# A change to a kernel

A Trainium2 kernel in Tile for eight cores. Each change is traced through the code before it is run; then its result is given, and at the end why.

## The reference

~~~python
import numpy as np
import jax
import jax.numpy as jnp
def _softmax(x, axis=-1):
    return jax.nn.softmax(x, axis=axis)
def _gelu(x):
    return jax.nn.gelu(x, approximate=True)
def _silu(x):
    return jax.nn.silu(x)
def _sigmoid(x):
    return jax.nn.sigmoid(x)
def _layernorm(x, axis=-1, eps=1e-05):
    m = jnp.mean(x, axis=axis, keepdims=True)
    v = jnp.var(x, axis=axis, keepdims=True)
    return (x - m) / jnp.sqrt(v + eps)
def _scatter_add(tgt, idx, src, axis=0):
    return tgt.at[idx].add(src)
def _segment_sum(src, seg, n):
    return jax.ops.segment_sum(src, seg, n)
kernel_name = 'mk_seq_preln_d1_jaxref_r4_89ed1e'
def setup_float32(seed: int=0):
    np.random.seed(seed)
    _w = jnp.asarray
    def _L0_attn_setup():
        import jax, jax.numpy as jnp
        import numpy as np
        ALPHA = 1.2
        A = 1.0
        BANDWIDTH = 1.0
        D_INTRINSIC = 2
        SPHERE_RADIUS = 1.0
        NUM_HEADS = 16
        HIDDEN = 256
        HEAD_DIM = HIDDEN // NUM_HEADS
        EPS = 1e-07
        def _l2norm(t):
            n = jnp.sqrt(jnp.sum(t * t, axis=-1, keepdims=True))
            return t / jnp.maximum(n, 1e-12)
        key = jax.random.key(0)
        k1, k2, k3, k4, k5 = jax.random.split(key, 5)
        B, S = (2, 512)
        scale = 0.02
        return {'x': jax.random.normal(k1, (B, S, HIDDEN), dtype=jnp.float32), 'w_qkv': jax.random.normal(k2, (3 * HIDDEN, HIDDEN), dtype=jnp.float32) * scale, 'b_qkv': jnp.zeros((3 * HIDDEN,), dtype=jnp.float32), 'w_out': jax.random.normal(k3, (HIDDEN, HIDDEN), dtype=jnp.float32) * scale, 'b_out': jnp.zeros((HIDDEN,), dtype=jnp.float32)}
    _L0_attn_in = _L0_attn_setup()
    def _L0_ffn_setup():
        import jax, jax.numpy as jnp
        import numpy as np
        TOP_K = 2
        key = jax.random.key(0)
        ks = jax.random.split(key, 8)
        B, S, D = (2, 512, 256)
        N_r, N_s = (16, 2)
        u = jax.random.normal(ks[0], (B, S, D), dtype=jnp.float32)
        centroids = jax.random.normal(ks[1], (N_r, D), dtype=jnp.float32)
        expert_biases = jnp.zeros((N_r,), dtype=jnp.float32)
        Wr = jax.random.normal(ks[2], (N_r, D, D), dtype=jnp.float32) * (1.0 / np.sqrt(D))
        br = jax.random.normal(ks[3], (N_r, D), dtype=jnp.float32) * 0.01
        Ws = jax.random.normal(ks[4], (N_s, D, D), dtype=jnp.float32) * (1.0 / np.sqrt(D))
        bs = jax.random.normal(ks[5], (N_s, D), dtype=jnp.float32) * 0.01
        return {'u': u, 'centroids': centroids, 'expert_biases': expert_biases, 'Wr': Wr, 'br': br, 'Ws': Ws, 'bs': bs}
    _L0_ffn_in = _L0_ffn_setup()
    _d = {'L0_attn_x': _L0_attn_in['x'], 'L0_attn_w_qkv': _L0_attn_in['w_qkv'], 'L0_attn_b_qkv': _L0_attn_in['b_qkv'], 'L0_attn_w_out': _L0_attn_in['w_out'], 'L0_attn_b_out': _L0_attn_in['b_out'], 'L0_ffn_centroids': _L0_ffn_in['centroids'], 'L0_ffn_expert_biases': _L0_ffn_in['expert_biases'], 'L0_ffn_Wr': _L0_ffn_in['Wr'], 'L0_ffn_br': _L0_ffn_in['br'], 'L0_ffn_Ws': _L0_ffn_in['Ws'], 'L0_ffn_bs': _L0_ffn_in['bs']}
    _x0 = _d['L0_attn_x']
    _d['L0_attn_x'] = jax.random.normal(jax.random.fold_in(jax.random.key(0), 1), (2, 2048, 256), dtype=_x0.dtype)
    del _x0
    return _d
def reference_float32(L0_attn_x, L0_attn_w_qkv, L0_attn_b_qkv, L0_attn_w_out, L0_attn_b_out, L0_ffn_centroids, L0_ffn_expert_biases, L0_ffn_Wr, L0_ffn_br, L0_ffn_Ws, L0_ffn_bs):
    def _L0_attn_ref(x, w_qkv, b_qkv, w_out, b_out):
        import jax, jax.numpy as jnp
        import numpy as np
        ALPHA = 1.2
        A = 1.0
        BANDWIDTH = 1.0
        D_INTRINSIC = 2
        SPHERE_RADIUS = 1.0
        NUM_HEADS = 16
        HIDDEN = 256
        HEAD_DIM = HIDDEN // NUM_HEADS
        EPS = 1e-07
        def _l2norm(t):
            n = jnp.sqrt(jnp.sum(t * t, axis=-1, keepdims=True))
            return t / jnp.maximum(n, 1e-12)
        B, S, H = x.shape
        qkv = x @ w_qkv.T + b_qkv
        q, k, v = jnp.split(qkv, 3, axis=-1)
        to_heads = lambda t: t.reshape(B, S, NUM_HEADS, HEAD_DIM).transpose(0, 2, 1, 3)
        q = _l2norm(to_heads(q))
        k = _l2norm(to_heads(k))
        v = to_heads(v)
        cos = jnp.einsum('bhsd,bhtd->bhst', q, k)
        g_dist = jnp.arccos(jnp.clip(cos, -1.0 + EPS, 1.0 - EPS)) * SPHERE_RADIUS
        attn_score = (1.0 + g_dist / BANDWIDTH ** 0.5) ** (-D_INTRINSIC - ALPHA)
        n_r = jnp.sum(attn_score, axis=-1)
        n_c = jnp.sum(attn_score, axis=-2)
        k_tilde = (n_r ** (-A))[..., :, None] * attn_score * (n_c ** (-A))[..., None, :]
        probs = k_tilde / jnp.maximum(jnp.sum(k_tilde, axis=-1, keepdims=True), 1e-12)
        out = jnp.einsum('bhst,bhtd->bhsd', probs, v)
        out = out.transpose(0, 2, 1, 3).reshape(B, S, H)
        return out @ w_out.T + b_out
    def _L0_ffn_ref(u, centroids, expert_biases, Wr, br, Ws, bs):
        import jax, jax.numpy as jnp
        import numpy as np
        TOP_K = 2
        N_r = centroids.shape[0]
        N_s = Ws.shape[0]
        raw_scores = jnp.einsum('bsd,ed->bse', u, centroids)
        s = jax.nn.softmax(raw_scores + expert_biases, axis=-1)
        topk_vals, topk_idx = jax.lax.top_k(s, TOP_K)
        g_topk = jnp.sum(jax.nn.one_hot(topk_idx, N_r, dtype=s.dtype) * topk_vals[..., None], axis=-2)
        xe = jnp.einsum('bsd,eod->bseo', u, Wr) + br
        routed = jnp.einsum('bse,bseo->bso', g_topk, xe)
        shared = (jnp.einsum('bsd,eod->bso', u, Ws) + jnp.sum(bs, axis=0)) / N_s
        return u + routed + shared
    x = L0_attn_x
    x = x + _L0_attn_ref(_layernorm(x, axis=-1), L0_attn_w_qkv, L0_attn_b_qkv, L0_attn_w_out, L0_attn_b_out)
    x = x + _L0_ffn_ref(_layernorm(x, axis=-1), L0_ffn_centroids, L0_ffn_expert_biases, L0_ffn_Wr, L0_ffn_br, L0_ffn_Ws, L0_ffn_bs)
    return x
_drawn_inputs = setup_float32
def setup_float32(seed=0):
    import zlib
    import numpy as np
    out = dict(_drawn_inputs(seed))
    spreads = {'L0_attn_b_qkv': (0.0, 0.1),
     'L0_attn_b_out': (0.0, 0.1),
     'L0_ffn_expert_biases': (0.0, 0.8)}
    factors = {'L0_attn_w_qkv': 8.0, 'L0_ffn_br': 8.0, 'L0_ffn_bs': 8.0}
    for name, (base, spread) in spreads.items():
        noise = np.random.default_rng([zlib.crc32(name.encode()), seed]).standard_normal(out[name].shape)
        drawn = base * np.exp(spread * noise) if base else spread * noise
        out[name] = jnp.asarray(drawn.astype(out[name].dtype))
    for name, factor in factors.items():
        out[name] = (out[name] * factor).astype(out[name].dtype)
    return out
def setup_inputs():
    return {k: jnp.asarray(v).astype(jnp.bfloat16) for k, v in setup_float32(0).items()}
def reference(**inputs):
    out = reference_float32(**{k: v.astype(jnp.float32) for k, v in inputs.items()})
    return jax.tree.map(lambda v: v.astype(jnp.bfloat16), out)
~~~

## The kernel

This version passes the check below. Parts that the changes do not touch are left out, as marked.

~~~python
import contextlib
import concourse.bass as bass
from concourse import mybir
from concourse.masks import make_identity
AF = mybir.ActivationFunctionType
ALU = mybir.AluOpType
AX = mybir.AxisListType
F32 = mybir.dt.float32
BF = mybir.dt.bfloat16
W0, W1, WS, WK = 0.28515625, -0.07795442226014163, -0.35251475566331525, 0.016096759107270136
W4, W8, W16 = 0.310546875, 0.365234375, 0.10107421875
AY = 1.045
EPS_C = 2.0e-5
NH = 4
NT = 16
S = 2048
D = 256
def input_shard_spec():
    return {"L0_attn_x": ("core_a", None, None)}
def kernel(tc, ins, outs):
    nc = tc.nc
    x_d = ins["L0_attn_x"]
# ... lines 23 to 35 left out
    ):
# ... lines 37 to 41 left out
        att = contextlib.ExitStack()
        wk = att.enter_context(tc.sbuf_pool(name="work", bufs=2))
        p1s = contextlib.ExitStack()
        pro = p1s.enter_context(tc.sbuf_pool(name="pro", bufs=1))
        ET = mybir.EngineType
        man = contextlib.ExitStack()
        man.enter_context(tc.manual_schedule(engines={ET.PE, ET.Activation, ET.DVE, ET.Pool}))
        x_sb = pro.tile([128, 16, 256], BF, name="x_sb")
        xv = x_d[0].rearrange("(j p) d -> p j d", p=128)
        wq = pro.tile([64, 3, 256], BF, name="wq")
        nc.sync.dma_start(out=wq[:], in_=wqkv_d.rearrange("(a r) d -> r a d", a=3)[bass.ds(g * 64, 64), :, :])
        for q in range(4):
            (nc.scalar if q < 2 else nc.sync).dma_start(out=x_sb[:, q * 4:(q + 1) * 4, :], in_=xv[:, q * 4:(q + 1) * 4, :])
        bq = cp.tile([128, 3, 64], BF, name="bq")
        nc.sync.dma_start(out=bq[:], in_=bqkv_d.rearrange("(a r) -> a r", a=3)[:, bass.ds(g * 64, 64)].partition_broadcast(128))
        xTd = pro.tile([128, 2, 1024], BF, name="xTd")
        nc.sync.dma_start_transpose(out=xTd[:], in_=x_d[0][1024:2048, :])
        ebb = cp.tile([128, 16], BF, name="ebb")
        nc.sync.dma_start(out=ebb[:], in_=eb_d[:].partition_broadcast(128))
        brt = cp.tile([18, 256], BF, name="brt")
        nc.sync.dma_start(out=brt[0:16, :], in_=br_d[:, :])
        nc.sync.dma_start(out=brt[16:18, :], in_=bs_d[:, :])
        bot = cp.tile([1, 256], BF, name="bot")
        nc.sync.dma_start(out=bot[:], in_=bo_d[:].unsqueeze(0))
        xo = cp.tile([128, 4, 256], BF, name="xo")
        nc.sync.dma_start(
            out=xo[:], in_=x_d[0][bass.ds(g * 512, 512), :].rearrange("(i p) d -> p i d", p=128))
        ident = cp.tile([128, 128], BF, name="ident")
        make_identity(nc, ident[:])
        cmat = pro.tile([128, 2, 256], BF, name="cmat")
        nc.gpsimd.memset(cmat[:], -1.0 / 256)
        identf = cp.tile([128, 128], F32, name="identf")
        make_identity(nc, identf[:])
        epst = cp.tile([128, 2], F32, name="epst")
        nc.vector.memset(epst[:], 1e-5)
        AS, AK = WS * WS / 2, WK * WK / 2
        COEF = (-1.0, 1.0, W4, W8, W16)
        im0 = wk.tile([128, NT, 3, 64], BF, name="qkimg0", bufs=1)
        im1 = wk.tile([128, NT, 2, 64], BF, name="qkimg", bufs=1)
        for im, eng in ((im0, nc.vector), (im1, nc.gpsimd)):
            eng.memset(im[:, :, :, 49:64], 0.0)
            eng.memset(im[:, :, :, 16:17], 1.0)
            eng.memset(im[:, :, 1, 16:17], 0.0)
            eng.memset(im[:, :, 0, 49:50], W0 / W1)
            eng.memset(im[:, :, 1, 49:50], 1.0)
        idw = cp.tile([128, 3, 128], BF, name="idw")
        for i, w in enumerate((W4, W8, W16)):
            nc.gpsimd.tensor_scalar(out=idw[:, i, :], in0=ident[:], scalar1=w, scalar2=0.0, op0=ALU.mult, op1=ALU.add)
        for kd in range(2):
            nc.vector.tensor_scalar(out=cmat[:, kd, kd * 128:(kd + 1) * 128], in0=ident[:], scalar1=-1.0 / 256, scalar2=None, op0=ALU.add)
        one = cp.tile([128, 1], BF, name="one")
        nc.vector.memset(one[:], 1.0)
        sgn = cp.tile([128, 4], F32, name="sgn")
        nc.vector.memset(sgn[:], 1.0)
        nc.vector.memset(sgn[:, 0:2], -1.0)
        sel2 = cp.tile([128, 2, 128], BF, name="sel2")
        nc.gpsimd.memset(sel2[:], 0.0)
        for r in range(2):
            for c in range(2):
                nc.gpsimd.tensor_copy(sel2[64 * c:64 * c + 64, r, 64 * r:64 * r + 64], ident[64 * c:64 * c + 64, 64 * c:64 * c + 64])
        accs = []
        for i in range(6):
            accs.append(cp.tile([128, 4], F32, name=f"acc{i}"))
        vb = wk.tile([128, NH, NT, 5, 17], BF, name="vb", bufs=1)
        vps = []
        for i in range(2):
            vp = wk.tile([128, NT, 5, 32], BF, name=f"vp{i}", bufs=1)
            nc.gpsimd.memset(vp[:, :, :, 18:32], 0.0)
            vps.append(vp)
        for m, w in enumerate(COEF):
            nc.gpsimd.memset(vb[:, :, :, m, 16:17], w)
            for i in range(2):
                nc.gpsimd.memset(vps[i][:, :, m, 17:18], w)
        nc.scalar.activation(out=epst[0:1, 1:2], in_=epst[0:1, 0:1], func=AF.Sqrt)
        st = pro.tile([128, 16, 6], F32, name="st")
        mv = pro.tile([128, 16, 2], F32, name="mv")
        xT = pro.tile([128, 8, 2, 128], BF, name="xT")
        def xt(j, kd):
            return xT[:, j, kd, :] if j < 8 else xTd[:, kd, (j - 8) * 128:(j - 7) * 128]
        def x_t(q):
            px = I_px[q] = pc.tile([128, 1024], BF, name="px", tag="c")
            for jj in range(4):
                for kd in range(2):
                    o0 = (jj * 2 + kd) * 128
                    nc.tensor.transpose(px[:, o0:o0 + 128], x_sb[:, q * 4 + jj, kd * 128:(kd + 1) * 128], ident[:])
        def x_e(q):
            (nc.scalar.copy if q == 0 else nc.vector.tensor_copy)(xT[:, q * 4:(q + 1) * 4, :, :].rearrange("p j k t -> p (j k t)"), I_px[q][:])
        I_px = {}
        def x_stat(*js):
            for j in js:
                nc.vector.bn_stats(st[:, j, :], x_sb[:, j, :])
        def x_aggr(*js):
            for j in js:
                nc.vector.bn_aggr(mv[:, j, :], st[:, j, :])
        def x_stat_act(j):
            xj = pro.tile([128, 256], BF, name="xj", bufs=2)
            nc.scalar.activation(out=xj[:], in_=x_sb[:, j, :], func=AF.Copy, scale=-1.0 / 4096, accum_out=mv[:, j, 0:1])
            xj2 = pro.tile([128, 256], BF, name="xj2", bufs=2)
            nc.scalar.activation(out=xj2[:], in_=x_sb[:, j, :], func=AF.Square, scale=1.0 / 16, bias=mv[:, j, 0:1],
                                 accum_out=mv[:, j, 1:2])
        wraw = pro.tile([128, 2, 192], BF, name="wraw")
        wqT0 = pro.tile([128, 2, 2, 16], BF, name="wqT0")
        wqTr = pro.tile([128, 2, 160], BF, name="wqTr")
# ... lines 145 to 148 left out
        pw = pav.tile([128, 1024], BF, name="pw", tag="av")
# ... lines 150 to 157 left out
        pwc = pnc.tile([128, 1024], F32, name="pwc", tag="pn")
# ... lines 159 to 168 left out
        pq0 = pm_.tile([128, 512], F32, name="pq0", tag="m")
        def qk0(q):
            for j in range(q * 4, q * 4 + 4):
                for kd in range(2):
                    nc.tensor.matmul(pq0[:, j * 32:(j + 1) * 32], xt(j, kd),
                                     wqT0[:, kd, :, :].rearrange("p a c -> p (a c)"), start=(kd == 0), stop=(kd == 1))
        rstd = pro.tile([128, 16], F32, name="rstd")
        q0f = wk.tile([128, NT, 2, 16], F32, name="q0f", bufs=1)
        qkr = wk.tile([128, NT, 160], F32, name="qkr", bufs=1)
        HD = [dict() for _ in range(NH)]
        lo, hi = slice(0, NT // 2), slice(NT // 2, NT)
        def inv_std(js):
            nc.scalar.activation(out=rstd[:, js], in_=mv[:, js, 1], func=AF.Sqrt, bias=epst[:, 0:1])
        def inv_std_r(js):
            nc.vector.reciprocal(rstd[:, js], rstd[:, js])
        def q0_m(js):
            nc.vector.tensor_tensor(out=q0f[:, js, :, :], in0=pq0[:].rearrange("p (j a d) -> p j a d", j=NT, a=2)[:, js, :, :],
                                    in1=rstd[:, js].unsqueeze(2).unsqueeze(3).to_broadcast([128, NT // 2, 2, 16]), op=ALU.mult)
        def q0_a(js):
            (nc.vector if js is lo else nc.gpsimd).tensor_tensor(
                out=q0f[:, js, :, :], in0=q0f[:, js, :, :],
                in1=bq[:, 0:2, 0:16].unsqueeze(1).to_broadcast([128, NT // 2, 2, 16]), op=ALU.add)
        GR = ((0, 1, 2, 3, 4, 5), (6, 7, 15), (9, 10, 11, 12, 13, 14))
        def rest_cols(t, j):
            n = GR[t].index(j)
            return n // 3 * 512 + n % 3 * 160
        def rest_mm(t, js=None, ps=None):
            if ps is None:
                ps = pnc.tile([128, 1024], F32, name="pqr", tag="pn") if t != 1 else pav.tile([128, 512], F32, name="pqr", tag="av")
            for j in js or GR[t]:
                rest_one(ps, rest_cols(t, j), j)
            return ps
        def rest_one(ps, o0, j):
            for kd in range(2):
                nc.tensor.matmul(ps[:, o0:o0 + 160], xt(j, kd), wqTr[:, kd, :], start=(kd == 0), stop=(kd == 1))
        def rest_ev1(ps, o0, j):
            nc.scalar.activation(out=qkr[:, j, :], in_=ps[:, o0:o0 + 160], func=AF.Copy, scale=rstd[:, j:j + 1])
        def rest_ev(t, ps, *js):
            for j in js:
                rest_ev1(ps, rest_cols(t, j), j)
        def rest_dve(t, ps, j, n):
            o0 = rest_cols(t, j)
            nc.vector.tensor_tensor(out=qkr[:, j:j + n, :], in0=ps[:, o0:o0 + 160 * n].rearrange("p (j c) -> p j c", j=n),
                                    in1=rstd[:, j:j + n].unsqueeze(2).to_broadcast([128, n, 160]), op=ALU.mult)
        def qk_src(h):
            if h == 0:
                return q0f[:]
            return qkr[:, :, 0:96].rearrange("p j (a h d) -> p j a h d", a=2, h=3)[:, :, :, h - 1, :]
        ALL = slice(0, NT)
        def norm_a(h, js=ALL):
            if js.start == 0:
                HD[h]["sq"] = wk.tile([128, NT, 2, 16], F32, name="sq", bufs=1)
            t = qk_src(h)[:, js, :, :]
            if h == 0 and js.start > 0:
                nc.scalar.activation(out=HD[h]["sq"][:, js, :, :], in_=t, func=AF.Square)
                return
            (nc.vector if h == 0 else nc.gpsimd).tensor_tensor(out=HD[h]["sq"][:, js, :, :], in0=t, in1=t, op=ALU.mult)
        def norm_b(h, js):
            if js.start == 0:
                HD[h]["n2"] = wk.tile([128, NT, 2], F32, name="n2", bufs=1)
            n2 = HD[h]["n2"]
            nc.vector.tensor_reduce(out=n2[:, js, :], in_=HD[h]["sq"][:, js, :, :], axis=AX.X, op=ALU.add)
            if h == 0 or js.stop == NT:
                ms = js if h == 0 else ALL
                nc.vector.tensor_scalar(out=n2[:, ms, :], in0=n2[:, ms, :], scalar1=1e-24, scalar2=None, op0=ALU.max)
        def norm_c(h, js=ALL):
            n2 = HD[h]["n2"][:, js, :]
            nc.scalar.activation(out=n2, in_=n2, func=AF.Sqrt)
        def prep_r(h, js=ALL):
            n2 = HD[h]["n2"][:, js, :]
            nc.vector.reciprocal(n2, n2)
        def prep_a(h, js):
            H = HD[h]
            if js.start == 0:
                H["qn"] = wk.tile([128, NT, 2, 16], F32, name="qn", bufs=1)
            nj = js.stop - js.start
            nc.vector.tensor_tensor(out=H["qn"][:, js, :, :], in0=qk_src(h)[:, js, :, :],
                                    in1=H["n2"][:, js, :].unsqueeze(3).to_broadcast([128, nj, 2, 16]), op=ALU.mult)
        def v_terms(h, ms):
            for m in ms:
                nc.gpsimd.tensor_scalar(out=vb[:, h, :, m, 0:16], in0=qkr[:, :, 96 + h * 16:112 + h * 16],
                                        scalar1=COEF[m], scalar2=0.0, op0=ALU.mult, op1=ALU.add)
        snd = cp.tile([128, 8, 4, NH, 16], BF, name="snd")
        rcv = cp.tile([128, 8, 4, NH, 16], BF, name="rcv")
        def prep_b(h, js=ALL):
            (nc.vector if h == 0 else nc.gpsimd).tensor_copy((im1 if h else im0)[:, js, 0:2, 0:16], HD[h]["qn"][:, js, :, :])
        def prep_c(h, a, js=ALL):
            im = im1 if h else im0
            lo = (33, 17)[a]
            nc.vector.tensor_tensor(out=im[:, js, a, lo:lo + 16], in0=HD[h]["qn"][:, js, a, :], in1=im[:, js, a, 0:16], op=ALU.subtract)
        def prep_d(h, js=ALL):
            im = im1 if h else im0
            cpy = nc.gpsimd.tensor_copy if h else nc.vector.tensor_copy if js.start else nc.scalar.copy
            cpy(im[:, js, 0, 17:33], im[:, js, 0, 0:16])
            cpy(im[:, js, 1, 33:49], im[:, js, 1, 0:16])
        def prep_e(h, js):
            nc.gpsimd.tensor_copy(im0[:, js, 2, 0:49], im0[:, js, 0, 0:49])
        def prep_f(h):
            H = HD[h]
            kaug = H["kaug"] = wk.tile([128, NT, 17], BF, name="kaug")
            nc.gpsimd.tensor_scalar(out=kaug[:, :, 0:16], in0=H["qn"][:, :, 1, :], scalar1=W1, scalar2=0.0,
                                    op0=ALU.mult, op1=ALU.add)
            nc.gpsimd.memset(kaug[:, :, 16:17], W0)
        def images(h):
            H = HD[h]
            H["qk"] = wk.tile([128, S], BF, name="qkT")
            H["kq"] = wk.tile([128, S], BF, name="kqT")
            H["qsb"] = wk.tile([128, 1], BF, name="qsb")
        def prep_X(h):
            images(h)
            qk_, kq_ = HD[h]["qk"], HD[h]["kq"]
            nc.sync.dma_start_transpose(out=qk_[:].rearrange("p (j t) -> p j t", j=NT), in_=im1[:].rearrange("p j a d -> p (j a d)"))
            nc.sync.dma_start(out=kq_[0:50, :], in_=qk_[64:114, :])
            nc.sync.dma_start(out=kq_[64:113, :], in_=qk_[0:49, :])
        def qsum_p(h):
            H = HD[h]
            H["pqs"] = pm_.tile([128, 512], F32, name="pqs", tag="m")
            for j in range(NT):
                nc.tensor.matmul(H["pqs"][0:50, 0:1], (im1 if h else im0)[:, j, 0, 0:50], one[:], start=(j == 0), stop=(j == NT - 1))
        def qsum_e(h):
            nc.vector.tensor_scalar(out=HD[h]["qsb"][0:50, :], in0=HD[h]["pqs"][0:50, 0:1], scalar1=W1, scalar2=None, op0=ALU.mult)
        def prep_T(h, a, half):
            H = HD[h]
            if a == 0 and half == 0:
                images(h)
            pool, tag = (pc, "c") if half == 0 else ((pm_, "m"), (pav, "av"))[a]
            pt = H["pt", a, half] = pool.tile([128, 1024], BF, name="pt", tag=tag)[:, :]
            for jj in range(8):
                nc.tensor.transpose(pt[:, jj * 128:(jj + 1) * 128],
                                    im0[:, half * 8 + jj, a:a + 2, :].rearrange("p a d -> p (a d)"), ident[:])
        def prep_E(h, a, half):
            H = HD[h]
            pt = H["pt", a, half]
            dst = (H["qk"], H["kq"])[a]
            (nc.scalar.copy if half == 0 else nc.vector.tensor_copy)(dst[:, half * 1024:(half + 1) * 1024], pt)
        NI = NH * NT
        I = [dict() for _ in range(NI)]
        def qk(i, u):
            h, j = divmod(i, NT)
            ps = pc.tile([128, 1024], F32, name="ps", tag="c")
            I[i]["ps", u] = ps
            for v in range(2):
                n = u * 2 + v
                nc.tensor.matmul(ps[:, v * 512:(v + 1) * 512],
                                 HD[h][("kq", "qk")[v]][64 * v:64 * v + 49, j * 128:(j + 1) * 128],
                                 HD[h][("qk", "kq")[v]][64 * v:64 * v + 49, n * 512:(n + 1) * 512], start=True, stop=True)
        def act_s(i, u):
            if u == 0:
                I[i]["s"] = tp.tile([128, S], BF, name="s_t", bufs=6)
                I[i]["k"] = tp.tile([128, S], BF, name="k_t", bufs=6)
            nc.scalar.activation(out=I[i]["s"][:, u * 1024:(u + 1) * 1024], in_=I[i]["ps", u][:], func=AF.Sqrt,
                                 scale=-AS, bias=AS * (1 + EPS_C), accum_out=accs[i % 6][:, u:u + 1])
        def act_k(i, u):
            nc.scalar.activation(out=I[i]["k"][:, u * 1024:(u + 1) * 1024], in_=I[i]["ps", u][:], func=AF.Sqrt,
                                 scale=AK, bias=AK * (1 + EPS_C), accum_out=accs[i % 6][:, 2 + u:3 + u])
        def dve_y(i):
            y = I[i]["y4"] = tp.tile([128, S], BF, name="y", bufs=5)
            nc.vector.tensor_scalar(out=y[:], in0=I[i]["s"][:], scalar1=-AY / abs(WS), scalar2=1.0,
                                    op0=ALU.mult, op1=ALU.add)
        def dve_y2(i):
            y = I[i]["y4"]
            nc.vector.tensor_tensor(out=y[:], in0=y[:], in1=y[:], op=ALU.mult)
        def dve_y4(i):
            y = I[i]["y4"]
            nc.vector.tensor_tensor(out=y[:], in0=y[:], in1=y[:], op=ALU.mult)
        def dve_y8(i):
            y8 = I[i]["y8"] = tp.tile([128, S], BF, name="y8", bufs=4)
            nc.vector.tensor_tensor(out=y8[:], in0=I[i]["y4"][:], in1=I[i]["y4"][:], op=ALU.mult)
        def dve_first():
            y = I[0]["y4"] = tp.tile([128, S], BF, name="y", bufs=5)
            y8 = I[0]["y8"] = tp.tile([128, S], BF, name="y8", bufs=4)
            for u in range(2):
                sl = slice(u * 1024, (u + 1) * 1024)
                nc.vector.tensor_scalar(out=y[:, sl], in0=I[0]["s"][:, sl], scalar1=-AY / abs(WS), scalar2=1.0,
                                        op0=ALU.mult, op1=ALU.add)
                for t in (y, y, y8):
                    nc.vector.tensor_tensor(out=t[:, sl], in0=y[:, sl], in1=y[:, sl], op=ALU.mult)
        def pool_y16(i):
            y16 = I[i]["y16"] = tp.tile([128, S], BF, name="y16", bufs=4)
            for u in range(2):
                sl = slice(u * 1024, (u + 1) * 1024)
                nc.gpsimd.tensor_tensor(out=y16[:, sl], in0=I[i]["y8"][:, sl], in1=I[i]["y8"][:, sl], op=ALU.mult)
        def dve_y16(i):
            y16 = I[i]["y16"] = tp.tile([128, S], BF, name="y16", bufs=4)
            nc.vector.tensor_tensor(out=y16[:], in0=I[i]["y8"][:], in1=I[i]["y8"][:], op=ALU.mult)
        def ncsum(i, which):
            if which == 0:
                last = i == NI - 1
                I[i]["pn"] = (pc if last else pnc).tile([128, 2, 512], F32, name="pn", tag="c" if last else "pn")
# ... lines 358 to 366 left out
        def red(i):
            part = I[i]["part"] = wk.tile([128, 2], BF, name="part", bufs=3)
            pn = I[i]["pn"][:, :, 0:128]
            with nc.allow_low_precision(reason="partial column sums feed a bf16 matmul"):
                if True:
                    for r in range(2):
                        junk = wk.tile([128, 128], BF, name="junk")
                        nc.scalar.activation(out=junk[:], in_=pn[:, r, :], func=AF.Copy, accum_out=part[:, r:r + 1])
                else:
                    nc.vector.tensor_reduce(out=part[:], in_=pn, axis=AX.X, op=ALU.add)
        def selmm(i):
            h, j = divmod(i, NT)
            I[i]["sel"] = pm_.tile([128, 512], F32, name="sl", tag="m")
            o = I[i]["sel"][:, 0:1]
            nc.tensor.matmul(o, identf[:], I[i]["ncs"][:], start=True, stop=False)
            for r in range(2):
                nc.tensor.matmul(o, sel2[:, r, :], I[i]["part"][:, r:r + 1], start=False, stop=False)
            nc.tensor.matmul(o, HD[h]["kq"][0:50, j * 128:(j + 1) * 128], HD[h]["qsb"][0:50, :], start=False, stop=True)
        def small_a(i):
            j5 = wk.tile([128, 4], F32, name="j5")
            ncs = I[i]["ncs"] = wk.tile([128, 1], F32, name="ncs", bufs=4)
            nc.vector.scalar_tensor_tensor(out=j5[:], in0=accs[i % 6][:], scalar=1.0, in1=sgn[:], op0=ALU.mult,
                                           op1=ALU.mult, accum_out=ncs[:])
        def small_b(i, part):
            h, j = divmod(i, NT)
            if part == 0:
                I[i]["nct"] = wk.tile([128, 1], F32, name="nct", bufs=4)
                nc.vector.reciprocal(I[i]["nct"][:], I[i]["sel"][:, 0:1])
            else:
                nc.vector.tensor_scalar(out=vps[h % 2][:, j, :, 0:17], in0=vb[:, h, j, :, :], scalar1=I[i]["nct"][:],
                                        scalar2=None, op0=ALU.mult)
        def avmm(i):
            h, j = divmod(i, NT)
            if j == 0:
                HD[h]["av"] = pav.tile([128, 512], F32, name="av")
            av = HD[h]["av"]
            for m, key in enumerate(("s", "k", "y4", "y8", "y16")):
                t = I[i][key]
                for n in range(4):
                    nc.tensor.matmul(av[32 * n:32 * n + 32, :], vps[h % 2][:, j, m, :], t[:, n * 512:(n + 1) * 512],
                                     start=(j == 0 and m == 0), stop=False, tile_position=(0, 32 * n))
        def he_m(h):
            pmm = HD[h]["pmm"] = pm_.tile([128, 512], F32, name="pmm", tag="m")
            for j in range(NT):
                nc.tensor.matmul(pmm[0:17, 0:32], HD[h]["kaug"][:, j, :], vps[h % 2][:, j, 1, :], start=(j == 0),
                                 stop=(j == NT - 1))
        def he_me(h):
            H = HD[h]
            mh = H["mh"] = wk.tile([17, 32], BF, name="mh")
            ml = H["ml"] = wk.tile([17, 32], BF, name="ml")
            nc.vector.tensor_copy(mh[:], H["pmm"][0:17, 0:32])
            nc.vector.tensor_tensor(out=ml[:], in0=H["pmm"][0:17, 0:32], in1=mh[:], op=ALU.subtract)
        def he_lin(h):
            H = HD[h]
            for t, last in ((H["mh"], False), (H["ml"], True)):
                for n in range(4):
                    nc.tensor.matmul(H["av"][32 * n:32 * n + 32, :], t[:], H["qk"][0:17, n * 512:(n + 1) * 512],
                                     start=False, stop=last, tile_position=(0, 32 * n))
        def he_o(h):
            H = HD[h]
            H["ob"] = wk.tile([128, 512], F32, name="ob", bufs=1)
            nc.scalar.copy(H["ob"][:], H["av"][:])
        def he_t(h):
            H = HD[h]
            pt2 = H["pt2"] = pm_.tile([128, 512], F32, name="pt2", tag="m")
            for i in range(4):
                nc.tensor.transpose(pt2[:, i * 128:(i + 1) * 128], H["ob"][:, i * 128:(i + 1) * 128], identf[:])
        def he_te(h):
            H = HD[h]
            ot = H["ot"] = wk.tile([128, 4, 4, 32], F32, name="ot", bufs=1)
            nc.scalar.copy(ot[:].rearrange("p i n m -> p (i n m)"), H["pt2"][:])
        def he_d(h):
            ot = HD[h]["ot"]
            den = wk.tile([128, 4, 4], F32, name="den")
            nc.vector.scalar_tensor_tensor(out=den[:], in0=ot[:, :, :, 17], scalar=1e-12, in1=ot[:, :, :, 16],
                                           op0=ALU.mult, op1=ALU.max)
            nc.vector.reciprocal(den[:], den[:])
            (nc.vector if h == NH - 1 else nc.gpsimd).tensor_tensor(
                out=snd[:, bass.ds(b4, 4), :, h, :].rearrange("p n i d -> p i n d"),
                in0=ot[:, :, :, 0:16], in1=den[:].unsqueeze(3).to_broadcast([128, 4, 4, 16]), op=ALU.mult)
        wrT = wp.tile([128, 2, 16, 256], BF, name="wrT")
        wsr = wp.tile([128, 2, 2, 256], BF, name="wsr")
        wsT = wp.tile([128, 2, 256], BF, name="wsT")
        woT = wp.tile([128, 2, 256], BF, name="woT")
        cenT = wp.tile([128, 2, 16], BF, name="cenT")
        def w_dma(n):
            if n < 4:
                for e in range(n * 4, n * 4 + 4):
                    nc.sync.dma_start_transpose(out=wrT[:, :, e, :], in_=wr_d[e])
                return
            for e in range(2):
                nc.sync.dma_start_transpose(out=wsr[:, :, e, :], in_=ws_d[e])
            nc.sync.dma_start_transpose(out=woT[:], in_=wo_d[:, :])
            nc.sync.dma_start_transpose(out=cenT[:], in_=cen_d[:, :])
        def ws_sum():
            nc.gpsimd.tensor_tensor(out=wsr[:, :, 0, :], in0=wsr[:, :, 0, :], in1=wsr[:, :, 1, :], op=ALU.add)
        def ws_half():
            nc.gpsimd.tensor_scalar(out=wsT[:], in0=wsr[:, :, 0, :], scalar1=0.5, scalar2=0.0, op0=ALU.mult, op1=ALU.add)
        ones1 = cp.tile([1, 128], BF, name="ones1")
        def late_consts():
            nc.gpsimd.memset(ones1[:], 1.0)
            nc.gpsimd.memset(snd[:], 0.0)
        def v_add(js):
            nc.gpsimd.tensor_tensor(out=qkr[:, js, 96:160], in0=qkr[:, js, 96:160],
                                    in1=bq[:, 2, :].unsqueeze(1).to_broadcast([128, NT // 2, 64]), op=ALU.add)
        def qk_add(js):
            t = qkr[:, js, 0:96].rearrange("p j (a c) -> p j a c", a=2)
            nc.gpsimd.tensor_tensor(out=t, in0=t, in1=bq[:, 0:2, 16:64].unsqueeze(1).to_broadcast([128, NT // 2, 2, 48]), op=ALU.add)
# ... lines 475 to 490 left out
        wrm = pc.tile([128, 1024], F32, name="wrm", tag="c")
        def warm_up(n):
            for _ in range(n):
                nc.tensor.matmul(wrm[:, 0:512], ident[:], x_sb[:, 0:2, :].rearrange("p j d -> p (j d)"), start=True, stop=True)
# ... lines 495 to 536 left out
        rest_dve(2, p2, 9, 3)
        qk(0, 0)
        prep_T(0, 0, 1)
        prep_T(0, 1, 1)
        rest_mm(2, range(12, 15), p2)
        prep_E(0, 0, 1)
        prep_E(0, 1, 1)
        rest_dve(2, p2, 12, 3)
        qk_add(lo)
        v_add(hi)
        v_terms(0, range(5))
        prep_f(0)
        p1s.close()
        tp = att.enter_context(tc.sbuf_pool(name="tiles", bufs=1, reuse_waits="tile"))
        xp, xr, xe, xg, xl = {}, {}, {}, {}, {}
        def at(d, i, fn, *args):
            d.setdefault(i, []).append((fn, args))
        def run(d, i):
            for fn, args in d.pop(i, ()):
                fn(*args)
        def pe_then_read(i, p, e, *args):
            at(xp, i, p, *args)
            at(xr, i, e, *args)
        at(xg, 3, qk_add, hi)
        for h in range(NH):
            base = h * NT
            if h + 1 < NH:
                b0 = base if h else 3
                at(xg, b0 + 0, norm_a, h + 1)
                at(xe, b0 + 1, norm_b, h + 1, lo)
                at(xe, b0 + 2, norm_b, h + 1, hi)
                at(xr, b0 + 3, norm_c, h + 1)
                at(xe, b0 + 4, prep_r, h + 1)
                at(xe, b0 + 5, prep_a, h + 1, lo)
                at(xe, b0 + 7, prep_a, h + 1, hi)
                for m in range(5):
                    at(xg, base + 10 + m, v_terms, h + 1, (m,))
                at(xg, b0 + 8, prep_b, h + 1)
                at(xe, b0 + 8, prep_c, h + 1, 0)
                at(xe, b0 + 9, prep_c, h + 1, 1)
                at(xg, b0 + 9, prep_d, h + 1)
                at(xg, base + 15, prep_f, h + 1)
                at(xe, b0 + 10, prep_X, h + 1)
                pe_then_read(b0 + 12, qsum_p, qsum_e, h + 1)
            pe_then_read(base + NT + 3, he_m, he_me, h)
            at(xl, base + NT + 4, he_lin, h)
            at(xr, base + NT + 4, he_o, h)
            pe_then_read(base + NT + 5, he_t, he_te, h)
            at(xe, base + NT + 6, he_d, h)
        pe_then_read(1, qsum_p, qsum_e, 0)
        for n in range(5):
            at(xe, (2, 18, 20, 34, 36)[n], w_dma, n)
        at(xg, 48, ws_sum)
        at(xg, 51, ws_half)
        at(xg, 12, late_consts)
        if True:
            for i in range(NI + 8):
                def ok(lag):
                    return 0 <= i - lag < NI
                if ok(0):
                    qk(i, 1)
                    act_s(i, 0)
                    act_k(i, 0)
# ... lines 600 to 602 left out
                elif ok(1):
                    dve_y(i - 1)
                run(xg, i)
                if ok(2) and i - 2 < NI - 1:
                    pool_y16(i - 2)
                ts = [t for t in ((i - 3, i - 2) if i == NI + 1 else (i - 3,)) if 0 <= t < NI and i < NI + 2]
                late = i % NT == 6 and NT < i < NI
                for t in ts:
# ... lines 611 to 615 left out
                if ok(4):
                    small_b(i - 4, 0 if late else 2)
                run(xp, i)
                for t in ts:
# ... lines 620 to 652 left out
        def bank(name, dt=F32):
            return pe8.tile([128, 512 if dt == F32 else 1024], dt, name=name, tag="b")
# ... lines 655 to 660 left out
        at = cp2.tile([128, 4, 4, 64], BF, name="at")
        atT = cp2.tile([128, 4, 2, 128], BF, name="atT")
        x1 = cp2.tile([128, 4, 256], F32, name="x1")
        st2 = cp2.tile([128, 4, 6], F32, name="st2")
        mv2 = cp2.tile([128, 4, 2], F32, name="mv2")
        rs2 = cp2.tile([128, 4], F32, name="rs2")
        u32 = cp2.tile([128, 4, 256], F32, name="u32")
        uh = cp2.tile([128, 4, 256], BF, name="uh")
        ul = cp2.tile([128, 4, 256], BF, name="ul")
        xu = cp2.tile([128, 4, 256], F32, name="xu")
        uT = cp2.tile([128, 4, 2, 2, 128], BF, name="uT")
        pos = []
        for i in range(4):
            pos.append(bank("po")[:, 0:256])
            nc.tensor.matmul(pos[i], ones1[:], bot[:], start=True, stop=False)
            nc.tensor.matmul(pos[i], ident[:], xo[:, i, :], start=False, stop=False)
        for i in range(4):
            nc.vector.tensor_copy(at[:, i, :, :], rcv[:, bass.ds(b4, 4), i, :, :].rearrange("p r h d -> p r (h d)"))
        for i2, cpy in enumerate((nc.scalar.copy, nc.vector.tensor_copy)):
            pa = bank("pa", BF)
            for v in range(2):
                for kd in range(2):
                    o0 = v * 256 + kd * 128
                    nc.tensor.transpose(pa[:, o0:o0 + 128], at[:, i2 * 2 + v, kd * 2:kd * 2 + 2, :].rearrange("p r x -> p (r x)"),
                                        ident[:])
            cpy(atT[:, i2 * 2:i2 * 2 + 2, :, :].rearrange("p i k t -> p (i k t)"), pa[:, 0:512])
        for i in range(4):
            for kd in range(2):
                nc.tensor.matmul(pos[i], atT[:, i, kd, :], woT[:, kd, :], start=False, stop=(kd == 1))
            nc.vector.bn_stats(st2[:, i, :], pos[i])
            nc.vector.bn_aggr(mv2[:, i, :], st2[:, i, :])
# ... lines 692 to 696 left out
        def n_u(i):
            nc.vector.tensor_scalar(out=u32[:, i, :], in0=x1[:, i, :], scalar1=mv2[:, i, 0:1], scalar2=rs2[:, i:i + 1],
                                    op0=ALU.subtract, op1=ALU.mult)
            nc.scalar.copy(uh[:, i, :], u32[:, i, :])
        def n_l(i):
            (nc.gpsimd if i < 2 else nc.vector).tensor_tensor(out=ul[:, i, :], in0=u32[:, i, :], in1=uh[:, i, :], op=ALU.subtract)
        def n_xu(i):
            nc.gpsimd.tensor_tensor(out=xu[:, i, :], in0=x1[:, i, :], in1=u32[:, i, :], op=ALU.add)
        warm = bank("warm")
        def spin(n):
            for _ in range(n):
                nc.tensor.matmul(warm[:], ident[:], wrT[:, 0, 0:2, :].rearrange("p e o -> p (e o)"), start=True, stop=True)
        spin(7)
        for i in range(4):
            n_u(i)
        for i in (0, 1, 2, 3):
            n_l(i)
        for i in (0, 2, 1, 3):
            pu = bank("pu", BF)
            for l, t in enumerate((uh, ul)):
                for kd in range(2):
                    o0 = (l * 2 + kd) * 128
                    nc.tensor.transpose(pu[:, o0:o0 + 128], t[:, i, kd * 128:(kd + 1) * 128], ident[:])
            spin(1)
            (nc.scalar.copy if i < 2 else nc.vector.tensor_copy)(
                uT[:, i, :, :, :].rearrange("p l k t -> p (l k t)"), pu[:, 0:512])
        for i in range(4):
            n_xu(i)
        pr = bank("pr")
        dum = cp2.tile([1, 1], F32, name="dum")
        nc.scalar.activation(out=dum[:], in_=epst[0:1, 0:1], func=AF.Exp)
        for i in range(4):
            n = 0
            for l in range(2):
                for kd in range(2):
                    nc.tensor.matmul(pr[:, i * 16:(i + 1) * 16], uT[:, i, l, kd, :], cenT[:, kd, :],
                                     start=(n == 0), stop=(n == 3))
                    n += 1
        U = {}
        def unit_mm(k):
            i, b = divmod(k, 8)
            U[k] = bank("pe2")
            for kd in range(2):
                nc.tensor.matmul(U[k][:], uT[:, i, 0, kd, :], wrT[:, kd, 2 * b:2 * b + 2, :].rearrange("p e o -> p (e o)"),
                                 start=(kd == 0), stop=(kd == 1))
        for k in range(4):
            unit_mm(k)
        sc = cp2.tile([128, 4, 16], F32, name="sc")
        nc.vector.tensor_tensor(out=sc[:], in0=pr[:, 0:64].rearrange("p (i e) -> p i e", i=4),
                                in1=ebb[:].unsqueeze(1).to_broadcast([128, 4, 16]), op=ALU.add)
        m8 = cp2.tile([128, 4, 8], F32, name="m8")
        for i in range(4):
            nc.vector.max(out=m8[:, i, :], in_=sc[:, i, :])
        ex = cp2.tile([128, 4, 16], F32, name="ex")
        nc.vector.tensor_tensor(out=ex[:], in0=sc[:], in1=m8[:, :, 0:1].to_broadcast([128, 4, 16]), op=ALU.subtract)
        nc.scalar.activation(out=ex[:], in_=ex[:], func=AF.Exp)
        msk = cp2.tile([128, 4, 16], F32, name="msk")
        nc.vector.tensor_tensor(out=msk[:], in0=sc[:], in1=m8[:, :, 1:2].to_broadcast([128, 4, 16]), op=ALU.is_ge)
        den2 = cp2.tile([128, 4], F32, name="den2")
        nc.vector.tensor_reduce(out=den2[:], in_=ex[:], axis=AX.X, op=ALU.add)
        gate = cp2.tile([128, 4, 16], F32, name="gate")
        nc.vector.tensor_tensor(out=gate[:], in0=ex[:], in1=msk[:], op=ALU.mult)
        nc.vector.reciprocal(den2[:], den2[:])
        nc.vector.tensor_tensor(out=gate[:], in0=gate[:], in1=den2[:].unsqueeze(2).to_broadcast([128, 4, 16]), op=ALU.mult)
        gb = cp2.tile([128, 4, 16], BF, name="gb")
        nc.vector.tensor_copy(gb[:], gate[:])
        pg = bank("pg", BF)
        for i in range(4):
            nc.tensor.transpose(pg[0:16, i * 128:(i + 1) * 128], gb[:, i, :], ident[:])
        gT = cp2.tile([18, 512], BF, name="gT")
        nc.gpsimd.memset(gT[:], 0.5)
        for k in (4, 5, 6):
            unit_mm(k)
        acc = cp2.tile([128, 4, 2, 256], F32, name="acc2")
        yo = cp2.tile([128, 4, 256], BF, name="yo")
        bas = cp2.tile([128, 4, 256], F32, name="bas")
        tmps = [[] for _ in range(4)]
        def base_mm(i2):
            pb = pbs[i2] = bank("pb")[:].rearrange("p (v o) -> p v o", v=2)
            for v in range(2):
                i = i2 * 2 + v
                for kd in range(2):
                    nc.tensor.matmul(pb[:, v, :], uT[:, i, 0, kd, :], wsT[:, kd, :], start=(kd == 0), stop=False)
                nc.tensor.matmul(pb[:, v, :], gT[:, i * 128:(i + 1) * 128], brt[:], start=False, stop=True)
        pbs = {}
        def base_ev(i2):
            nc.scalar.copy(bas[:, i2 * 2:i2 * 2 + 2, :].rearrange("p i o -> p (i o)"), pbs[i2].rearrange("p i o -> p (i o)"))
        def scaled(out, k, q):
            i, b = divmod(k, 8)
            nc.scalar.activation(out=out, in_=U[k][:, q * 256:(q + 1) * 256], func=AF.Copy, scale=gate[:, i, b * 2 + q:b * 2 + q + 1])
        def added(out, k, q, old):
            i, b = divmod(k, 8)
            nc.vector.scalar_tensor_tensor(out=out, in0=U[k][:, q * 256:(q + 1) * 256], scalar=gate[:, i, b * 2 + q:b * 2 + q + 1],
                                           in1=old, op0=ALU.mult, op1=ALU.add)
        ON_ACT = ((0, 2, 4, 6), (0, 2, 4, 5, 7), (1, 3, 4, 6, 7), (1, 3, 4, 6, 7))
        begun = {}
        def unit_ev(k):
            i, b = divmod(k, 8)
            if b in ON_ACT[i]:
                t = wk2.tile([128, 2, 256], BF, name="tmp", bufs=10)
                for q in range(2):
                    scaled(t[:, q, :], k, q)
                n = tmps[i]
                n.append(t)
                if len(n) in (2, 3) and i < 3:
                    nc.gpsimd.tensor_tensor(out=n[0][:], in0=n[0][:], in1=t[:], op=ALU.add)
# ... lines 803 to 808 left out
        nf = cp2.tile([128, 4, 256], F32, name="nf")
# ... lines 810 to 823 left out
        ev = [cp2.tile([128, 8, 256], BF, name=f"ev{i}") for i in range(4)]
# ... lines 825 to 827 left out
        def gather(i):
            gsem = cc.sems[i]
            inc = cc.remote_dma_broadcast_einops(ev[i][:], yo[:, i, :], remote_sem=gsem, repeat="R p f -> S p R f")
            cc.wait_inc(gsem, inc, acquire=[ev[i][:]])
            nc.sync.dma_start(out=outv[:, :, i, :], in_=ev[i][:])
# ... lines 833 to 854 left out
~~~

## The check

Each version is built for the chip and then run in the instruction-level simulator with its race detector on. The run must end, and the outputs must be finite and agree with the reference within bounds. A version can fail by a data race, a semaphore race, a deadlock, NaN or inf, wrong values, a read of memory that it has not written, or a refusal by the build. The simulator fills memory that was never written with NaN and refuses most reads of bytes that still belong to an earlier tile. Tile gives a tile its slot at its first write; tiles of one tag take their slots in the order in which the code first writes them, while other ready work may be reordered; a deadlock over slots is found when the kernel is built. The race detector takes semaphore waits and drains, with what follows from them, as order. Queue order serves between TensorE's matmuls and transposes, except in the row-tile case below; on another engine it does not order a compute instruction's write after an earlier compute instruction's read, whatever the distance. It also counts as data races, when nothing orders them, two engines on one PSUM bank and 32-partition quadrant, reads included; two matmuls from different row tiles of one tiling mode into one bank and quadrant; and two Pool instructions in which different Q7 cores both read or both write the same 16 partitions, the cores being counted from each operand's start partition. A wait on an engine's compute instruction covers its earlier compute instructions. Most reads of SBUF or PSUM bytes last written under another tensor's name are refused, padding included.

## Change 1, to the kernel above

~~~diff
--- before.py
+++ after.py
@@ -82,8 +82,8 @@
             eng.memset(im[:, :, :, 49:64], 0.0)
             eng.memset(im[:, :, :, 16:17], 1.0)
             eng.memset(im[:, :, 1, 16:17], 0.0)
-            eng.memset(im[:, :, 0, 49:50], W0 / W1)
-            eng.memset(im[:, :, 1, 49:50], 1.0)
+            eng.memset(im[:, :, 0, 49:51], W0 / W1)
+            eng.memset(im[:, :, 1, 49:51], 1.0)
         idw = cp.tile([128, 3, 128], BF, name="idw")
         for i, w in enumerate((W4, W8, W16)):
             nc.gpsimd.tensor_scalar(out=idw[:, i, :], in0=ident[:], scalar1=w, scalar2=0.0, op0=ALU.mult, op1=ALU.add)
@@ -263,12 +263,6 @@
             cpy(im[:, js, 1, 33:49], im[:, js, 1, 0:16])
         def prep_e(h, js):
             nc.gpsimd.tensor_copy(im0[:, js, 2, 0:49], im0[:, js, 0, 0:49])
-        def prep_f(h):
-            H = HD[h]
-            kaug = H["kaug"] = wk.tile([128, NT, 17], BF, name="kaug")
-            nc.gpsimd.tensor_scalar(out=kaug[:, :, 0:16], in0=H["qn"][:, :, 1, :], scalar1=W1, scalar2=0.0,
-                                    op0=ALU.mult, op1=ALU.add)
-            nc.gpsimd.memset(kaug[:, :, 16:17], W0)
         def images(h):
             H = HD[h]
             H["qk"] = wk.tile([128, S], BF, name="qkT")
@@ -408,20 +402,20 @@
         def he_m(h):
             pmm = HD[h]["pmm"] = pm_.tile([128, 512], F32, name="pmm", tag="m")
             for j in range(NT):
-                nc.tensor.matmul(pmm[0:17, 0:32], HD[h]["kaug"][:, j, :], vps[h % 2][:, j, 1, :], start=(j == 0),
+                nc.tensor.matmul(pmm[0:51, 0:32], (im1 if h else im0)[:, j, 1, 0:51], vps[h % 2][:, j, 1, :], start=(j == 0),
                                  stop=(j == NT - 1))
         def he_me(h):
             H = HD[h]
-            mh = H["mh"] = wk.tile([17, 32], BF, name="mh")
-            ml = H["ml"] = wk.tile([17, 32], BF, name="ml")
-            nc.vector.tensor_copy(mh[:], H["pmm"][0:17, 0:32])
-            nc.vector.tensor_tensor(out=ml[:], in0=H["pmm"][0:17, 0:32], in1=mh[:], op=ALU.subtract)
+            mh = wk.tile([51, 32], BF, name="mh")
+            mx = H["mx"] = wk.tile([51, 32], BF, name="mx")
+            nc.vector.tensor_scalar(out=mh[:], in0=H["pmm"][0:51, 0:32], scalar1=W1, scalar2=identf[0:51, 50:51],
+                                    op0=ALU.mult, op1=ALU.mult)
+            nc.vector.scalar_tensor_tensor(out=mx[:], in0=H["pmm"][0:51, 0:32], scalar=W1, in1=mh[:], op0=ALU.mult, op1=ALU.subtract)
         def he_lin(h):
             H = HD[h]
-            for t, last in ((H["mh"], False), (H["ml"], True)):
-                for n in range(4):
-                    nc.tensor.matmul(H["av"][32 * n:32 * n + 32, :], t[:], H["qk"][0:17, n * 512:(n + 1) * 512],
-                                     start=False, stop=last, tile_position=(0, 32 * n))
+            for n in range(4):
+                nc.tensor.matmul(H["av"][32 * n:32 * n + 32, :], H["mx"][:], H["qk"][0:51, n * 512:(n + 1) * 512],
+                                 start=False, stop=True, tile_position=(0, 32 * n))
         def he_o(h):
             H = HD[h]
             H["ob"] = wk.tile([128, 512], F32, name="ob", bufs=1)
@@ -545,7 +539,6 @@
         qk_add(lo)
         v_add(hi)
         v_terms(0, range(5))
-        prep_f(0)
         p1s.close()
         tp = att.enter_context(tc.sbuf_pool(name="tiles", bufs=1, reuse_waits="tile"))
         xp, xr, xe, xg, xl = {}, {}, {}, {}, {}
@@ -575,7 +568,6 @@
                 at(xe, b0 + 8, prep_c, h + 1, 0)
                 at(xe, b0 + 9, prep_c, h + 1, 1)
                 at(xg, b0 + 9, prep_d, h + 1)
-                at(xg, base + 15, prep_f, h + 1)
                 at(xe, b0 + 10, prep_X, h + 1)
                 pe_then_read(b0 + 12, qsum_p, qsum_e, h + 1)
             pe_then_read(base + NT + 3, he_m, he_me, h)
@@ -711,13 +703,12 @@
             n_u(i)
         for i in (0, 1, 2, 3):
             n_l(i)
-        for i in (0, 2, 1, 3):
+        for i in (0, 2, 3, 1):
             pu = bank("pu", BF)
             for l, t in enumerate((uh, ul)):
                 for kd in range(2):
                     o0 = (l * 2 + kd) * 128
                     nc.tensor.transpose(pu[:, o0:o0 + 128], t[:, i, kd * 128:(kd + 1) * 128], ident[:])
-            spin(1)
             (nc.scalar.copy if i < 2 else nc.vector.tensor_copy)(
                 uT[:, i, :, :, :].rearrange("p l k t -> p (l k t)"), pu[:, 0:512])
         for i in range(4):
@@ -759,7 +750,7 @@
         nc.vector.reciprocal(den2[:], den2[:])
         nc.vector.tensor_tensor(out=gate[:], in0=gate[:], in1=den2[:].unsqueeze(2).to_broadcast([128, 4, 16]), op=ALU.mult)
         gb = cp2.tile([128, 4, 16], BF, name="gb")
-        nc.vector.tensor_copy(gb[:], gate[:])
+        nc.gpsimd.tensor_copy(gb[:], gate[:])
         pg = bank("pg", BF)
         for i in range(4):
             nc.tensor.transpose(pg[0:16, i * 128:(i + 1) * 128], gb[:, i, :], ident[:])
~~~

### Trace

1. Hunks in order.
 - Image constants: the memsets in `im0` and `im1` widen from column 49 to columns 49 and 50, in a=0 (`W0 / W1`) and a=1 (1.0).
 - `prep_f` is deleted, and with it the `kaug` tile (wk pool, two slots).
 - `he_m`: the stationary operand becomes `(im1 if h else im0)[:, j, 1, 0:51]`, and the output becomes `pmm[0:51, 0:32]` (pool `pm_`, tag "m").
 - `he_me`: `mh` and `mx` are [51, 32] BF; `identf[0:51, 50:51]` is a pointer scalar.
 - `he_lin`: four matmuls with K=51 instead of eight with K=17, into `av`.
 - The `prep_f` calls go: one before `p1s.close()`, and one per later head at `base + 15`.
 - Tail: the `pu` loop order becomes 0, 2, 3, 1, without `spin(1)`. The `gb` copy moves from Vector to Pool.

2. Image columns. Each image is 64 columns wide. Columns 49:64 are zeroed first, then 49:51 are set by the same engine on the same tile, and Tile orders the overlapping writes. Who else reads column 50? `qsum_p` takes `0:50`, `selmm` takes `kq[0:50]`, and `qk` takes 49 rows. The h≥1 copies move `qk_[64:114]` (k columns 0..49) and `qk_[0:49]`. None reaches column 50, so the old readers see nothing new.

3. Algebra of the new linear term. The k image holds hi k in 0:16, 0 in column 16, lo k in 17:33, hi k in 33:49, and 1, 1 in 49:51. The q image holds hi q, 1, hi q, lo q, and W0/W1 twice. So pmm rows are Σk_hi v, 0, Σk_lo v, Σk_hi v, Σv, Σv. `identf[p, 50]` is 1 only at p=50, so `mh` is zero except row 50, which is bf16(W1·Σv). Then `mx` row 49 is bf16(W1·Σv) and row 50 is the rounding remainder. Multiplied by the q image this gives W1·q·k plus W0·Σv. W0/W1 is about -3.65799 and rounds to -3.65625, 0.05 % off; it moves W0 by about 1.4e-4, nearly evenly over all scores. The formula is sound provided that the image belongs to head h.

4. Are all 51 rows of `qk` written? For h=0, `prep_T` transposes `im0[:, .., a:a+2, :]`, 128 columns, and `prep_E` copies all partitions. For h≥1, `prep_X` transposes the whole of `im1` into `qk_`. Row 50 is therefore written under its own name. The moving columns of `vps`, 0:32, are covered by the scaled 0:17, the memset of column 17, and the zeros in 18:32.

5. Legality of the new operands. `he_m` writes 51 partitions of one bank, quadrants 0 and 1, with `start` on j=0; no other group shares the bank. `he_me` has one PSUM tensor input per Vector instruction: `pmm` alone in the first, `pmm` with `mh` from SBUF in the second. The pointer scalar starts at partition 0, as do the others. Outputs go to SBUF, so the rule on narrow PSUM writes does not apply. `he_lin` has K=51 from partition 0 and column positions 0, 32, 64, 96, matching the output quadrants. All row positions are 0, so no second row tile enters the bank.

6. Whose k does `im1` hold when `he_m(h)` reads it? `im1` is one tile (`bufs=1`, allocated once), shared by heads 1, 2 and 3. The read is `pe_then_read(base + NT + 3, he_m, he_me, h)`. Its writers for the next head are `at(xg, b0 + 8, prep_b, h + 1)`, the two `prep_c` at b0+8 and b0+9, and `prep_d` at b0+9.
 - h=0: reads `im0` at i=19. `im0` is written only for head 0, so this is right.
 - h=1: base=16, so `he_m(1)` is at i=35. With h=1, b0=base=16, so `prep_b(2)` runs at i=24 and `prep_c`/`prep_d` end at i=25. At i=35 `im1` holds head 2.
 - h=2: base=32, `he_m(2)` at i=51. `prep_b(3)` is at i=40, so `im1` holds head 3.
 - h=3: base=48, `he_m(3)` at i=67. No `h + 1 < NH`, so `im1` still holds head 3, which is right.

7. Could something in the schedule put the read earlier? `he_m(1)` needs `vps[1][:, j, 1, :]` for all 16 j of head 1. The call is placed at i=35 because `small_b(i - 4, ...)` for i-4=31 falls there. The code traces it after the i=24 writes, and Tile derives dependences from that traced order, so the wait makes it read head 2's bytes. This is an ordered read of finite, written data: no race and no stale-tile refusal. The removed code did not have this problem, because `prep_f(h+1)` at base+15 copied `qn` of that head into `kaug`, with two slots.

8. Size of the error. For heads 1 and 2 the term W1·q_h·Σk_h v' becomes W1·q_h·Σk_{h+1} v', with v' still of head h. W1 is -0.078, while a score at cos=0 is 2.57^(-3.2), about 0.049. With 16-wide heads, cos has spread about 0.25, so each implied weight shifts by about 0.02 to 0.03, roughly half the weight. Summed over 2048 keys most of that averages out, but Σkv does not vanish: k and v come from the same x. With v spread about 2.6 and a k-v correlation near 1/16, the head output is off by roughly 0.09 per component, against an attention output of perhaps 0.13. Through `w_out` (0.02 per entry, 256 inputs, half the heads affected) this is about 0.02 on x1. Router scores have spread near 16, so they shift by about 0.3, enough to change the top two for some tokens and so replace a whole expert's output there. The kernel's split of `u32` into `uh` and `ul` shows how much routing precision matters. The bounds are not printed, so crossing them is likely rather than proved.

9. Tail: does the `pu` order 0, 2, 3, 1 break slots? Each `pu` tile is transposed and evacuated before the next is named, and `uT` is indexed by i, so the result does not depend on order. `spin(1)` only wrote `warm`, which no printed line reads. The `gb` copy on Pool reads and writes SBUF only, both from partition 0, and the transposes into `pg` depend on it through Tile. The following Pool memset of `gT` also starts at partition 0, so core k keeps its own 16 partitions. This stays clean.

10. Space and removed waits. `kaug` goes and `mx` replaces `ml` with a few rows more, so SBUF shrinks. `im0` must now live until i=19 and `im1` until i=67; both sit in `wk`, which printed lines keep open over the main loop. `prep_b(2)` at i=24 is traced before `he_m(1)`, so no write waits for a later read and no cycle forms.

11. Weighing. Certain on every schedule: `he_m(1)` and `he_m(2)` use the next head's k images. Nothing stops, collides or becomes NaN, so the forecast is finite outputs differing from the reference. The remaining doubt is whether the bounds are loose enough to absorb it.

Verdict before the run: it gives wrong values (chance of passing: 6 in 100).

### Result

The version gave wrong values.

~~~text
AssertionError: relative error 3.759398e-02 > 2e-2
assert 0.03759397935582397 < 0.02
~~~

## Trying a fix

Step 6 found it: `he_m(1)` and `he_m(2)` read the next head's k from `im1`, giving the relative error 3.759398e-02 above 2e-2. Each image must outlive its `he_m`. Head 2 can take `im0`, free after i=19, without new space or a restored `kaug`.

~~~diff
--- before.py
+++ after.py
@@ -251,12 +251,23 @@
         snd = cp.tile([128, 8, 4, NH, 16], BF, name="snd")
         rcv = cp.tile([128, 8, 4, NH, 16], BF, name="rcv")
+        def image_of(h):
+            if h == 2:
+                return im0[:].rearrange("p j a d -> p (j a d)")[:, 0:NT * 128].rearrange("p (j a d) -> p j a d", j=NT, a=2)
+            return im1 if h else im0
+        def image_consts(h):
+            im = image_of(h)
+            nc.gpsimd.memset(im[:, :, :, 49:64], 0.0)
+            nc.gpsimd.memset(im[:, :, :, 16:17], 1.0)
+            nc.gpsimd.memset(im[:, :, 1, 16:17], 0.0)
+            nc.gpsimd.memset(im[:, :, 0, 49:51], W0 / W1)
+            nc.gpsimd.memset(im[:, :, 1, 49:51], 1.0)
         def prep_b(h, js=ALL):
-            (nc.vector if h == 0 else nc.gpsimd).tensor_copy((im1 if h else im0)[:, js, 0:2, 0:16], HD[h]["qn"][:, js, :, :])
+            (nc.vector if h == 0 else nc.gpsimd).tensor_copy(image_of(h)[:, js, 0:2, 0:16], HD[h]["qn"][:, js, :, :])
         def prep_c(h, a, js=ALL):
-            im = im1 if h else im0
+            im = image_of(h)
             lo = (33, 17)[a]
             nc.vector.tensor_tensor(out=im[:, js, a, lo:lo + 16], in0=HD[h]["qn"][:, js, a, :], in1=im[:, js, a, 0:16], op=ALU.subtract)
         def prep_d(h, js=ALL):
-            im = im1 if h else im0
+            im = image_of(h)
             cpy = nc.gpsimd.tensor_copy if h else nc.vector.tensor_copy if js.start else nc.scalar.copy
             cpy(im[:, js, 0, 17:33], im[:, js, 0, 0:16])
@@ -272,5 +283,6 @@
             images(h)
             qk_, kq_ = HD[h]["qk"], HD[h]["kq"]
-            nc.sync.dma_start_transpose(out=qk_[:].rearrange("p (j t) -> p j t", j=NT), in_=im1[:].rearrange("p j a d -> p (j a d)"))
+            nc.sync.dma_start_transpose(out=qk_[:].rearrange("p (j t) -> p j t", j=NT),
+                                        in_=image_of(h)[:, :, :, :].rearrange("p j a d -> p (j a d)"))
             nc.sync.dma_start(out=kq_[0:50, :], in_=qk_[64:114, :])
             nc.sync.dma_start(out=kq_[64:113, :], in_=qk_[0:49, :])
@@ -279,5 +291,5 @@
             H["pqs"] = pm_.tile([128, 512], F32, name="pqs", tag="m")
             for j in range(NT):
-                nc.tensor.matmul(H["pqs"][0:50, 0:1], (im1 if h else im0)[:, j, 0, 0:50], one[:], start=(j == 0), stop=(j == NT - 1))
+                nc.tensor.matmul(H["pqs"][0:50, 0:1], image_of(h)[:, j, 0, 0:50], one[:], start=(j == 0), stop=(j == NT - 1))
         def qsum_e(h):
             nc.vector.tensor_scalar(out=HD[h]["qsb"][0:50, :], in0=HD[h]["pqs"][0:50, 0:1], scalar1=W1, scalar2=None, op0=ALU.mult)
@@ -403,5 +415,5 @@
             pmm = HD[h]["pmm"] = pm_.tile([128, 512], F32, name="pmm", tag="m")
             for j in range(NT):
-                nc.tensor.matmul(pmm[0:51, 0:32], (im1 if h else im0)[:, j, 1, 0:51], vps[h % 2][:, j, 1, :], start=(j == 0),
+                nc.tensor.matmul(pmm[0:51, 0:32], image_of(h)[:, j, 1, 0:51], vps[h % 2][:, j, 1, :], start=(j == 0),
                                  stop=(j == NT - 1))
         def he_me(h):
@@ -552,4 +564,5 @@
             at(xr, i, e, *args)
         at(xg, 3, qk_add, hi)
+        at(xg, 22, image_consts, 2)
         for h in range(NH):
             base = h * NT
~~~

`im0` serves head 0 to i=19, then head 2 from i=22 to 51; `im1` serves head 1 to i=35, then head 3 from i=40 to 67. Every `he_m` reads its own k. The packed view moves the blocks, so its constants are set again, on Pool after the last reader. No SBUF is added. The remaining risks are the sliced source of `dma_start_transpose` and rounding that the first error hid; both look small. Chance of passing: 85 in 100.

The patched version passed the check.

The pass confirms the cause: with head 2's image in `im0` and head 3's reuse of `im1` only at i=40, every `he_m` reads its own head's k. The patch cures the fault and keeps the whole change; the rest of the change passes with it, no hunk tested alone. It gives up constants set once: Pool sets head 2's again at i=22, after `he_m(0)`. The printed lines show no other place to mend. The patched version was not run on a chip.

## Why change 1 failed

The rule comes from the code: a tile allocated once holds what its last writer, in traced order, left there. Tile orders each access after the earlier ones that it depends on; it does not keep a head's data for a read traced after the next head's writes.

Before the change, `prep_f` wrote the k half of each head's `qn`, scaled by `W1`, into that head's own `kaug`, which had two slots.

A chip would be harmed too (not run): the order of the reads is enforced, and the wrong data is fixed by the code.

The trace in hindsight. The forecast was right, by the right cause. Step 6 decided it: its times 24, 35, 40 and 51 recount correctly.

Step 2 is false in "None reaches column 50": `prep_T` transposes `im0[:, half * 8 + jj, a:a+2, :]`, all 64 columns of each block, and `prep_X` transposes the whole of `im1`. Step 4 itself says so. Row 50 is read as an operand only by `he_lin`, so nothing follows from the slip.

Step 8 rested on guesses: the k-v correlation, the 0.09 and the 0.13. Its doubt whether the bounds would absorb the error is settled by the failing run; whether changed routing carried that error is not shown. The patched version passes with the algebra of step 3 and the tail of step 9 unchanged, so together they stay within the bounds.

To carry over. When a change replaces a per-head copy by a later read of a buffer that other heads also write, list that buffer's writers for the following heads and compare their place in the schedule with the new read.
